# A change to a kernel

A Trainium2 kernel in raw Bass. Each change is traced through the code before it is run; then its result is given, and at the end why.

## The inputs

The reference program's inputs, by name, type and shape:

~~~text
x: float32 [8, 256, 144]
cond_1152: float32 [8, 144]
L0_cond_w_mod: float32 [144, 864]
L0_cond_b_mod: float32 [864]
L0_cond_w_qkv: float32 [144, 432]
L0_cond_b_qkv: float32 [432]
L0_cond_g_q: float32 [9]
L0_cond_g_k: float32 [9]
L0_cond_w_proj: float32 [144, 144]
L0_cond_b_proj: float32 [144]
L0_cond_w1: float32 [144, 576]
L0_cond_b1: float32 [576]
L0_cond_w2: float32 [576, 144]
L0_cond_b2: float32 [144]
~~~

## The kernel

This version passes the check below. Parts that the changes do not touch are left out, as marked.

~~~python
from contextlib import ExitStack
import concourse.bass as bass
from concourse import mybir
F32 = mybir.dt.float32
F16 = mybir.dt.float16
I32 = mybir.dt.int32
ACT = mybir.ActivationFunctionType
ALU = mybir.AluOpType
AX = mybir.AxisListType
ds = bass.ds
B, N, H = 8, 256, 144
NH, HD = 16, 9
MLP = 4 * H
P = 128
I = N // P
QKV = 3 * H
EPS = 1e-6
JG = 4
SLOT = 32
NC = 4
CW = H // NC
KR = 3 * CW + 2
HT = H // 2
FT = 120
NF = 5
FW = [FT, FT, FT, FT, MLP - 4 * FT]
U = 8
XS, WS = 2.0 ** 4, 2.0 ** 8
QS = 2.0 ** 12
# ... lines 30 to 37 stand in the diff
    def after(self, b, name):
        return b * len(self.names) + (self.names.index(name) + 1)
class Prep:
    def __init__(self, sem, tag):
        self.pool = Steps(sem(tag + "_pool"), "z0 z1 za xm")
        self.gain = Steps(sem(tag + "_gain"), "sh qg")
        self.dve = Steps(sem(tag + "_dve"), "ssum n1 n2 rstd kn qn khi klo qhi qlo kT qT")
        self.x = Steps(sem(tag + "_x"), "xhi xlo xT")
        self.act = Steps(sem(tag + "_act"), "sq raw ln y0")
        self.pe = Steps(sem(tag + "_pe"), "kT qT")
        self.qkv = Steps(sem(tag + "_qkv"), "qkv")
        self.xpe = Steps(sem(tag + "_xpe"), "xT")
class Stats:
    def __init__(self, sem, tag, tiles):
        self.tiles = tiles
        self.of = slice(tiles.start, tiles.stop)
        self.bn = sem(tag + "_bn")
        self.act = Steps(sem(tag + "_ln"), "ln y0")
        self.root = Steps(sem(tag + "_root"), "n1 n2 rstd")
def build(nc, x, cT, w_mod, b_mod, w_qkv, g_q, g_k, w_proj, b_proj, w1, w2, b2, ident, lo_rows, out):
    with ExitStack() as ctx:
        def sb(name, shape, dt=F32):
            return ctx.enter_context(nc.sbuf_tensor(name, shape, dt))
        def sem(name):
            return ctx.enter_context(nc.semaphore(name))
        id32 = sb("id32", [P, P])
        id16 = sb("id16", [P, P], F16)
        lo_row = sb("lo_row", [KR, 1])
        eps = sb("eps", [P, 1])
        c_sb = sb("c_sb", [HT, 2, B])
# ... lines 68 to 74 stand in the diff
        mbc = sb("mbc", [P, B, MODS * H])
        gqk = sb("gqk", [P, 2, HD])
# ... lines 77 to 86 left out
        wq_m = sb("wq_m", [KR, NC, 2 * NH])
        wq_h = sb("wq_h", [KR, NC, QKV], F16)
# ... lines 89 to 95 stand in the diff
        ly = sb("ly", [P, B * I])
        y0 = sb("y0", [P, B * I])
        nt = sb("nt", [P, B * I])
        rstd = sb("rstd", [P, B * I])
# ... lines 100 to 103 left out
        xT = sb("xT", [KR, NC, N], F16)
# ... lines 105 to 117 left out
        kT = [sb(f"kT{i}", [P, JG, N], F16) for i in range(2)]
# ... lines 119 to 123 left out
        pTs = sb("pTs", [P, NP, 4 * N])
        pT = [pTs[:, i, :].rearrange("p (g n) -> p g n", g=4) for i in range(NP)]
        wm_sb = pTs[0:HT].rearrange("p i n -> p (i n)")[:, 0:12 * H].rearrange("p (h n) -> p h n", h=2)
# ... lines 127 to 139 stand in the diff
        nt2 = sb("nt2", [P, B * I])
        minus_half = sb("minus_half", [P, T])
# ... lines 142 to 148 left out
        hT, zT, yo = [], [], []
# ... lines 150 to 158 left out
        w1_f = late[0:KR, at // 2:at // 2 + NC * MLP].rearrange("p (c n) -> p c n", c=NC)
        w1_h = late[0:KR, at - NC * MLP // 2:at].bitcast(F16).rearrange("p (c n) -> p c n", c=NC)
        ps_s = ctx.enter_context(nc.psum_tensor("ps_s", [P, 4, 512], F32))
        ps_o = ctx.enter_context(nc.psum_tensor("ps_o", [P, 2, 512], F32))
# ... lines 163 to 169 stand in the diff
        zeroed = sem("zeroed")
        ones_set = sem("ones_set")
# ... lines 172 to 178 stand in the diff
        set_act = Steps(sem("set_act"), "c_e")
        set_pe = sem("set_pe")
        pre = Prep(sem, "pre")
        gen_pe = sem("gen_pe")
        gen_max = sem("gen_max")
# ... lines 184 to 198 stand in the diff
        ln2_T = Steps(sem("ln2_T"), "zT0 zT1")
        stat2 = sem("stat2")
        root_dve = Steps(sem("root_dve"), "n1 n2 rstd")
# ... lines 202 to 208 stand in the diff
        fin_dve = Steps(sem("fin_dve"), "yg0 yo0 yg1 yo1")
        stored = [sem(f"stored{i}") for i in range(2)]
# ... lines 211 to 216 stand in the diff
            return S is prep and (not isinstance(b, int) or b > 0)
        def two_before(b):
            return not isinstance(b, int) or b > 1
        def needs_max(eng):
            eng.wait_ge(set_dve.sem, set_dve.after(0, "flag"))
            return eng.value_load(flag[0:1, 0:1], min_val=0, max_val=1)
        @block.sync
        def _(sp):
            sp.dma_start(c_sb[:], cT).then_inc(ld_c, 16)
            sp.dma_start(wm_sb, w_mod).then_inc(ld_wm, 16)
            sp.dma_start(id32[:], ident).then_inc(ld_id, 16)
            sp.dma_start(xall[:], x.rearrange("b (p i) c -> p b (i c)", i=I)).then_inc(ld_x, 16)
# ... lines 229 to 241 stand in the diff
                             yo[k % 2]).then_inc(stored[k % 2], 16)
            for n in range(2):
                sp.wait_ge(fin_dve.sem, fin_dve.after(NB - 1, f"yo{n}"))
                sp.dma_start(out[B - 2 + n].rearrange("(p i) c -> p (i c)", i=I),
                             yo[(NB - 1) % 2][:, n, :]).then_inc(stored[(NB - 1) % 2], 16)
            sp.wait_ge(stored[0], 16 * (NB // 2))
            sp.wait_ge(stored[1], 16 * (NB // 2 + 1))
        @block.gpsimd
        def _(pool):
# ... lines 251 to 259 left out
            for i in range(2):
                nc.gpsimd.memset(v[i][:, :, :, HD:HD + 1], 1.0 / UNSCALE).then_inc(ones_set, 1)
# ... lines 262 to 267 stand in the diff
                nc.gpsimd.tensor_tensor(z[:], z[:], rstd[:, ds(b * I, I)].unsqueeze(2).broadcast_to([P, I, H]),
                                        ALU.mult).then_inc(S.pool.sem, 1)
            def modulate(b, S):
# ... lines 271 to 275 left out
                nc.gpsimd.tensor_tensor(xa[:], z[:], mb(b, A1), ALU.mult).then_inc(S.pool.sem, 1)
                pool.wait_ge(S.pool.sem, S.pool.after(b, "za"))
# ... lines 278 to 285 stand in the diff
                nc.gpsimd.tensor_copy(qst[:, :, 3 * HD:3 * HD + 3],
                                      shift[:, ds(b, 1), :].rearrange("p o (t s) -> p (o t) s", s=3)
# ... lines 288 to 291 left out
                nc.gpsimd.tensor_tensor(qg[:], qn[:], gbc[:].rearrange("p (o h) d -> p o (h d)", o=1)
                                        .broadcast_to([P, I, H]), ALU.mult).then_inc(S.gain.sem, 1)
            def v_slots(b, par):
                pool.wait_ge(prep.act.sem, prep.act.after(b, "raw"))
                if two_before(b):
                    pool.wait_ge(summed, (b - 1) * U)
                nc.gpsimd.tensor_copy(v[par][:, :, :, 0:HD],
                                      raw[:, :, 2 * H:3 * H].rearrange("p i (h d) -> p i h d", d=HD)).then_inc(v_in, 1)
            with pool.If(needs_max(pool) == 1):
                pool.wait_ge(first_stats.root.sem, first_stats.root.after(0, "rstd"))
                pool.wait_ge(gen_stats.root.sem, gen_stats.root.after(0, "rstd"))
# ... lines 303 to 310 left out
            pool.wait_ge(first_stats.root.sem, first_stats.root.after(0, "rstd"))
# ... lines 312 to 314 left out
            modulate(1, prep)
# ... lines 316 to 344 stand in the diff
            iteration(B - 3, 1, norms=False)
# ... lines 346 to 352 stand in the diff
                return mbc[:, 2 * k:2 * k + 2, r * H:(r + 1) * H].unsqueeze(2).broadcast_to([P, 2, I, H])
            def modulate2(k):
# ... lines 355 to 357 left out
                nc.gpsimd.tensor_tensor(by_batch(z2a), by_batch(z2), m2(k, A2), ALU.mult).then_inc(ln2_mod.sem, 1)
                pool.wait_ge(ln2_mod.sem, ln2_mod.after(k, "za"))
# ... lines 360 to 372 stand in the diff
            nc.gpsimd.tensor_tensor(y2[:, EARLY:], ly2[:, EARLY:], minus_half[:], ALU.pow).then_inc(root_pool, 1)
            modulate2(3)
        @block.scalar
        def _(act):
            act.dma_start(gqk[:, 0, :], g_q.rearrange("(o c) -> o c", o=1).broadcast_to([P, HD])).then_inc(ld_g, 16)
            act.dma_start(gqk[:, 1, :], g_k.rearrange("(o c) -> o c", o=1).broadcast_to([P, HD])).then_inc(ld_g, 16)
            act.preload_act_table_set("natural_log_exp_and_others")
# ... lines 380 to 387 stand in the diff
                nc.scalar.activation(ly[:, S.of], mv[:, S.of, 1], ACT.Ln, bias=eps[:, 0:1]).then_inc(S.act.sem, 1)
# ... lines 389 to 391 left out
            def squares(b, S):
# ... lines 393 to 395 left out
                nc.scalar.activation(sq[:], ps_x[:, :, 0:2 * H], ACT.Square, scale=UNSCALE / 3.0).then_inc(S.act.sem, 1)
            def raw_out(b, S):
# ... lines 398 to 400 left out
                nc.scalar.activation(raw[:], ps_x[:, :, 0:QKV], ACT.Copy).then_inc(S.act.sem, 1)
# ... lines 402 to 406 left out
                    act.wait_ge(S.dve.sem, S.dve.after(b - 1, "rstd"))
# ... lines 408 to 420 left out
            def exponentials(n, u):
                act.wait_ge(scored, n * U + u + 1)
                if is_later(n) or u >= NP:
                    act.wait_ge(summed, n * U + (u - NP + 1))
# ... lines 425 to 433 stand in the diff
                act.wait_ge(root_act.sem, root_act.after(0, "ln"))
                nc.scalar.activation(y2[:, 0:EARLY], ly2[:, 0:EARLY], ACT.Exp, scale=-0.5).then_inc(root_act.sem, 1)
            def iteration(n, par, first=False, makes=True, ahead=True):
                exponentials(n, 0)
                if makes:
# ... lines 439 to 468 stand in the diff
                    if k >= 2:
                        act.wait_ge(y_pe, 2 * (k - 1))
                    nc.scalar.activation(hT[k % 2][0:FW[f], f, :], ps_s[0:FW[f], (NF * k + f) % 4, :],
                                         ACT.Gelu_apprx_tanh, scale=UNSCALE).then_inc(gelued, 1)
        @block.vector
        def _(dve):
            D = set_dve
# ... lines 476 to 481 stand in the diff
            nc.vector.reciprocal(c_s[:], c_e[:]).then_inc(D.sem, 1)
            done("c2")
            nc.vector.tensor_tensor(c_s[:], c_s[:], c_sb[:], ALU.mult).then_inc(D.sem, 1)
            dve.wait_ge(ld_g, 32)
            nc.vector.tensor_tensor(gp[:], gqk[:, 0, :], gqk[:, 1, :], ALU.mult).then_inc(D.sem, 1)
            done("gp")
            nc.vector.tensor_scalar(gneg[:], gp[:], -1.0, None, ALU.mult).then_inc(D.sem, 1)
            done("gneg")
            nc.vector.tensor_tensor(gabs[:], gp[:], gneg[:], ALU.max).then_inc(D.sem, 1)
            done("gabs")
            nc.vector.tensor_reduce(gmax[:], gabs[:], AX.X, ALU.max).then_inc(D.sem, 1)
            done("gmax")
            nc.vector.tensor_scalar(gsafe[:], gmax[:], 1e-30, None, ALU.max).then_inc(D.sem, 1)
            done("gsafe")
            nc.vector.reciprocal(ginv[:], gsafe[:]).then_inc(D.sem, 1)
# ... lines 497 to 499 left out
            nc.vector.tensor_scalar(escale[:], gsafe[:], 1.0 / (3.0 * QS * QS), None, ALU.mult).then_inc(D.sem, 1)
            nc.vector.tensor_scalar(flagf[:], gmax[:], SAFE_BOUND / 3.0, None, ALU.is_gt).then_inc(D.sem, 1)
            done("flagf")
            nc.vector.tensor_copy(flag[:], flagf[:]).then_inc(D.sem, 1)
            xi = xall[:].rearrange("p b (i c) -> p (b i) c", i=I)
            def x_stats(S):
                for t in S.tiles:
                    nc.vector.bn_stats(bst[:, t, :], xi[:, t, :]).then_inc(S.bn, 1)
            def x_aggregate(S):
                dve.wait_ge(S.bn, len(S.tiles))
                for t in S.tiles:
                    nc.vector.bn_aggr(mv[:, t, :], bst[:, t, :]).then_inc(S.bn, 1)
            def x_newton(S):
                dve.wait_ge(S.act.sem, S.act.after(0, "y0"))
                newton(nc, dve, S.root, 0, nt[:, S.of], y0[:, S.of], mv[:, S.of, 1], rstd[:, S.of])
            dve.wait_ge(ld_x, 16)
            x_stats(first_stats)
# ... lines 517 to 523 stand in the diff
            m3 = mod[:].rearrange("b (a k h) -> b a k h", a=2, k=3)
# ... lines 525 to 531 stand in the diff
            nc.vector.tensor_reduce(wq_m[:], wh, AX.X, ALU.add).then_inc(D.sem, 1)
            x_newton(first_stats)
            done("mean")
            nc.vector.scalar_tensor_tensor(wh, wq_m[:].unsqueeze(3).broadcast_to([KR, NC, 2 * NH, HD]), -1.0 / HD, wh,
                                           ALU.mult, ALU.add).then_inc(D.sem, 1)
            done("centred")
            nc.vector.tensor_scalar(wq_h[:], wq_f, WS, lo_row[:, 0:1], ALU.mult, ALU.mult).then_inc(D.sem, 1)
            done("wq_h")
            nc.vector.scalar_tensor_tensor(wq[:], wq_f, WS, wq_h[:], ALU.mult, ALU.subtract).then_inc(D.sem, 1)
            def stack(b, S):
                dve.wait_ge(S.pool.sem, S.pool.after(b, "xm"))
                if is_later(b, S):
                    dve.wait_ge(S.xpe.sem, S.xpe.after(b - 1, "xT"))
                xc = xm[:].rearrange("p i (c w) -> p (i c) w", w=CW)
                slots = xst[:, :, 0:3 * CW].rearrange("p t (s w) -> p t s w", w=CW)
                if not is_later(b, S):
                    dve.wait_ge(ones_set, 6)
                nc.vector.tensor_copy(slots[:, :, 0:3:2, :], xc.unsqueeze(2).broadcast_to([P, I * NC, 2, CW])
# ... lines 550 to 556 stand in the diff
                nc.vector.tensor_copy(xT[:], bank[0:KR]).then_inc(S.x.sem, 1)
            def sums(b, S):
                dve.wait_ge(S.act.sem, S.act.after(b, "sq"))
                nc.vector.tensor_reduce(ssum[:], sq[:].rearrange("p i (h d) -> p (i h) d", d=HD), AX.X, ALU.add
                                        ).then_inc(S.dve.sem, 1)
            def norm_qk(b, S):
                dve.wait_ge(S.act.sem, S.act.after(b, "y0"))
                newton(nc, dve, S.dve, b, qnt[:], qy0[:], ssum[:], qrs[:])
                dve.wait_ge(S.dve.sem, S.dve.after(b, "rstd"))
# ... lines 566 to 575 left out
                    dve.wait_ge(S.pe.sem, S.pe.after(b - 1, "kT"))
# ... lines 577 to 583 left out
            def split_q(b, S):
                dve.wait_ge(S.gain.sem, S.gain.after(b, "qg"))
                qh = qg[:].rearrange("p i (h d) -> p (i h) d", d=HD)
                slots = qst[:, :, 0:3 * HD].rearrange("p t (s d) -> p t s d", d=HD)
                nc.vector.tensor_copy(slots[:, :, 0:3:2, :], qh.unsqueeze(2).broadcast_to([P, I * NH, 2, HD])
                                      ).then_inc(S.dve.sem, 1)
                dve.wait_ge(S.dve.sem, S.dve.after(b, "qhi"))
                nc.vector.tensor_tensor(slots[:, :, 1, :], qh, slots[:, :, 0, :], ALU.subtract).then_inc(S.dve.sem, 1)
            def k_out(b, S, par):
                dve.wait_ge(S.pe.sem, S.pe.after(b, "kT"))
# ... lines 594 to 616 left out
            with dve.If(needs_max(dve) == 1):
# ... lines 618 to 620 left out
                dve.wait_ge(gen_stats.root.sem, gen_stats.root.after(0, "rstd"))
# ... lines 622 to 632 left out
            stack(0, prep)
            xT_out(0, prep)
# ... lines 635 to 641 stand in the diff
            split_q(0, prep)
# ... lines 643 to 645 left out
            def normalise(n):
                dve.wait_ge(post_pe.sem, post_pe.after(n, "otok"))
                ot = ps_x[:].rearrange("p i (h s) -> p (i h) s", s=SLOT)
                nc.vector.reciprocal(rden[:], ot[:, :, HD]).then_inc(post_dve.sem, 1)
                dve.wait_ge(post_dve.sem, post_dve.after(n, "rden"))
                nc.vector.tensor_tensor(o_tok[:], ot[:, :, 0:HD], rden[:].unsqueeze(2).broadcast_to([P, I * NH, HD]),
# ... lines 652 to 697 stand in the diff
            iteration(B - 2, 0, ahead=False)
            def standardise2(k):
                if k:
                    dve.wait_ge(ln2_mod.sem, ln2_mod.after(k - 1, "za"))
                xk = xall[:, 2 * k:2 * k + 2, :].rearrange("p b (i c) -> p (b i) c", i=I)
                for t in range(T):
                    nc.vector.tensor_scalar(z2[:, t, :], xk[:, t, :], mv2[:, T * k + t, 0:1],
                                            rstd2[:, T * k + t:T * k + t + 1],
                                            ALU.subtract, ALU.mult).then_inc(ln2_z.sem, 1)
            def stack2(k):
# ... lines 708 to 715 left out
                nc.vector.tensor_tensor(slots[:, :, 1, :], zc, slots[:, :, 0, :], ALU.subtract).then_inc(ln2_parts.sem, 1)
            def zT_out(k):
                for h in range(2):
                    dve.wait_ge(ln2_pe.sem, ln2_pe.after(k, f"zT{h}"))
                    if k >= 2:
# ... lines 721 to 727 stand in the diff
                dve.wait_ge(stat2, tiles.stop)
                r = slice(tiles.start, tiles.stop)
# ... lines 730 to 736 stand in the diff
                        dve.wait_ge(fin_dve.sem, fin_dve.after(k - 1, f"yo{n}"))
                    b = 2 * k + n
                    nc.vector.tensor_tensor(yg[:, n, :].rearrange("p (i c) -> p i c", i=I),
                                            ps_o[:, n, 0:I * H].rearrange("p (i c) -> p i c", i=I), mb(b, GM),
                                            ALU.mult).then_inc(fin_dve.sem, 1)
                    dve.wait_ge(fin_dve.sem, fin_dve.after(k, f"yg{n}"))
                    if k >= 2:
                        dve.wait_ge(stored[k % 2], 16 * (k // 2))
# ... lines 745 to 755 stand in the diff
            nc.vector.scalar_tensor_tensor(w1s[:], w1_f, WS, w1_h, ALU.mult, ALU.subtract).then_inc(w1_made, 1)
            projected(B - 2)
# ... lines 758 to 773 stand in the diff
            dve.wait_ge(root_pool, 2)
# ... lines 775 to 781 stand in the diff
            zT_out(3)
# ... lines 783 to 785 left out
        def _(pe):
            pe.wait_ge(ld_wm, 16)
            pe.wait_ge(set_dve.sem, set_dve.after(0, "c_s"))
            for a in range(2):
                for h in range(2):
                    mm = nc.tensor.matmul(ps_s[0:B, a, 0:3 * H], c_s[:, h, :], wm_sb[:, h, a * 3 * H:(a + 1) * 3 * H],
# ... lines 792 to 798 stand in the diff
                        tr = nc.tensor.transpose(bank[0:KR, c, i * P:(i + 1) * P], xst[:, i * NC + c, 0:KR], id16[:])
                tr.then_inc(S.xpe.sem, 1)
            def make_qkv(b, S):
                pe.wait_ge(S.x.sem, S.x.after(b, "xT"))
                for i in range(I):
                    for c in range(NC):
                        mm = nc.tensor.matmul(ps_x[:, i, 0:QKV], xT[:, c, i * P:(i + 1) * P], wq[:, c, :],
                                              start=(c == 0), stop=(c == NC - 1))
                mm.then_inc(S.qkv.sem, 1)
# ... lines 808 to 825 left out
            with pe.If(needs_max(pe) == 1):
                with pe.Fori(0, B) as b:
# ... lines 828 to 834 left out
                    for m in range(I * NH // 2):
# ... lines 836 to 838 left out
                        for g in range(2):
                            j, rows = 2 * (m % 8 // 4) + g, row_group(m % 4)
                            mm = nc.tensor.matmul(ps_x[:, m % 2, g * N:(g + 1) * N], qT[0][rows, j, i * P:(i + 1) * P],
                                                  kT[0][rows, j, :], start=True, stop=True)
                        mm.then_inc(gen_pe, 1)
# ... lines 844 to 850 stand in the diff
            def scores(n, u, par):
                hp, i = divmod(u, 2)
                if u == 0:
                    pe.wait_ge(prep.dve.sem, prep.dve.after(n, "qT"))
                if is_later(n) or u >= 2:
                    pe.wait_ge(exped, n * U + (u - 1))
                for half in range(2):
                    for a in range(2):
                        j, rows = 2 * (hp // 2) + half, row_group(2 * (hp % 2) + a)
                        mm = nc.tensor.matmul(ps_s[:, 2 * (u % 2) + a, half * N:(half + 1) * N],
                                              kT[par][rows, j, i * P:(i + 1) * P], qT[par][rows, j, :],
                                              start=True, stop=True)
                mm.then_inc(scored, 1)
            def values(n, u, par):
                j, i = divmod(u, 2)
# ... lines 866 to 880 stand in the diff
                        tr = nc.tensor.transpose(ot[:, i, j // 2, j % 2], oT[par][:, j, i * P:(i + 1) * P], id32[:])
                tr.then_inc(post_pe.sem, 1)
            def transpose_o_tok(n):
                pe.wait_ge(post_dve.sem, post_dve.after(n, "o"))
                ov = o_tok[:].rearrange("p (i h) d -> p i (h d)", i=I)
                for c in range(2):
                    for i in range(I):
                        tr = nc.tensor.transpose(ps_x[0:HT, 0, c * N + i * P:c * N + (i + 1) * P],
                                                 ov[:, i, c * HT:(c + 1) * HT], id32[:])
                tr.then_inc(post_pe.sem, 1)
            def project(n):
# ... lines 892 to 952 stand in the diff
            iteration(B - 2, 0, ahead=False)
# ... lines 954 to 963 left out
            def hidden(k, tiles):
                pe.wait_ge(ln2_T.sem, ln2_T.after(k, "zT1"))
                for f in tiles:
# ... lines 967 to 969 left out
                    for c in range(NC):
                        mm = nc.tensor.matmul(ps_s[0:FW[f], m % 4, :], w1s[:, c, f * FT:f * FT + FW[f]], zT[k % 2][:, c, :],
                                              start=(c == 0), stop=(c == NC - 1))
# ... lines 973 to 991 stand in the diff
            values(n, 1, par)
            scores(n, 3, par)
            values(n, 2, par)
# ... lines 995 to 1004 left out
            pe.wait_ge(gated, B - 1)
# ... lines 1006 to 1008 left out
            pe.wait_ge(exped, B * U)
            hidden(0, range(0, 2))
            transpose_o(n, par)
            hidden(0, range(2, 4))
# ... lines 1013 to 1019 stand in the diff
            mlp_out(0, range(1, 2))
            for k in range(1, NB):
                hidden(k, range(NF))
# ... lines 1023 to 1025 left out
def newton(nc, dve, steps, b, t, y, var, result):
    nc.vector.scalar_tensor_tensor(t, y, HALF_STEP, y, ALU.mult, ALU.mult).then_inc(steps.sem, 1)
    dve.wait_ge(steps.sem, steps.after(b, "n1"))
    nc.vector.scalar_tensor_tensor(t, var, EPS, t, ALU.add, ALU.mult).then_inc(steps.sem, 1)
    dve.wait_ge(steps.sem, steps.after(b, "n2"))
    nc.vector.scalar_tensor_tensor(result, t, 1.5, y, ALU.add, ALU.mult).then_inc(steps.sem, 1)
# ... lines 1032 to 1075 left out
~~~

## The check

Each version is built for the chip and then run in the instruction-level simulator with its race detector on. The run must end, and the outputs must be finite and agree with the reference within bounds. A version can fail by a data race, a semaphore race, a deadlock, NaN or inf, wrong values, a read of memory that it has not written, or a refusal by the build. The simulator fills memory that was never written with NaN and refuses most reads of bytes that still belong to an earlier tile.

## Change 1, to the kernel above

~~~diff
--- before.py
+++ after.py
@@ -30,8 +30,8 @@
 UNSCALE = 1.0 / (XS * WS)
 SAFE_BOUND = 60.0
 HALF_STEP = -0.5
-MODS = 8
-A1, A2, B1, B2, GA, GM, GAB, GMB = range(MODS)
+MODS = 6
+A1, A2, B1, B2, GA, GM = range(MODS)
 class Steps:
     def __init__(self, sem, names):
         self.sem, self.names = sem, names.split()
@@ -68,7 +68,6 @@
         c_e = sb("c_e", [HT, 2, B])
         c_s = sb("c_s", [HT, 2, B])
         bm_sb = sb("bm_sb", [B, 6 * H])
-        bias2 = sb("bias2", [B, 2, H])
         mod = sb("mod", [B, 6 * H])
         mrow = sb("mrow", [B, MODS, H])
         mod_rows = nc.dram_tensor("mod_rows", [B, MODS * H], F32).ap()
@@ -89,7 +88,7 @@
         wq = sb("wq", [KR, NC, QKV], F16)
         w1s = sb("w1s", [KR, NC, MLP], F16)
         w2_sb = sb("w2_sb", [FT, NF, H])
-        wp_sb = sb("wp_sb", [HT, 2, H])
+        wp_sb = sb("wp_sb", [HT + 1, 2, H])
         xall = sb("xall", [P, B, I * H])
         bst = sb("bst", [P, B * I, 6])
         mv = sb("mv", [P, B * I, 2])
@@ -127,13 +126,11 @@
         oT = [sb(f"oT{i}", [P, JG, N]) for i in range(2)]
         rden = sb("rden", [P, I * NH])
         o_tok = sb("o_tok", [P, I * NH, HD])
-        o_ch = sb("o_ch", [HT, 2, N])
+        o_ch = sb("o_ch", [HT + 1, 2, N])
         xt = sb("xt", [P, I, H])
         NB = B // 2
         T = 2 * I
         EARLY = (NB - 1) * T
-        bst2 = sb("bst2", [P, I, 6])
-        x1 = sb("x1", [P, I, H])
         mv2 = sb("mv2", [P, B * I, 2])
         ly2 = sb("ly2", [P, B * I])
         y2 = sb("y2", [P, B * I])
@@ -163,7 +160,7 @@
         ps_x = ctx.enter_context(nc.psum_tensor("ps_x", [P, 2, 512], F32))
         def bank16(i, c=4):
             return ps_x[:, i, :].bitcast(F16).rearrange("p (c n) -> p c n", c=c)
-        first_o = ps_o[:, 0, :].bitcast(F16).rearrange("p (c n) -> p c n", c=NC)
+        x_bank = ps_o[:, 0, :].bitcast(F16).rearrange("p (c n) -> p c n", c=NC)
         ld_c, ld_wm, ld_x, ld_wq, ld_id, ld_g, ld_w, ld_w1, ld_b = (
             sem(s) for s in "ld_c ld_wm ld_x ld_wq ld_id ld_g ld_w ld_w1 ld_b".split())
         rows_out = sem("rows_out")
@@ -172,7 +169,7 @@
         mod_bc = [sem(f"mod_bc{b}") for b in range(B)]
         w1_made = sem("w1_made")
         set_dve = Steps(sem("set_dve"), "eps c1 c2 c_s gp gneg gabs gmax gsafe ginv gbc escale flagf flag "
-                        "id16 mod mA mB mG mGB mean centred wq_h wq")
+                        "id16 mod mA mB mG mean centred wq_h wq")
         first_stats = Stats(sem, "first_stats", range(2 * I))
         rest_stats = Stats(sem, "rest_stats", range(2 * I, B * I))
         gen_stats = Stats(sem, "gen_stats", range(2 * I, B * I))
@@ -184,15 +181,17 @@
         gen_dve = Steps(sem("gen_dve"), "s0 hi r1 mid r2 lo")
         prep = Prep(sem, "prep")
         v_in = sem("v_in")
-        biased = sem("biased")
         scored = sem("scored")
         exped = sem("exped")
         summed = sem("summed")
         o_out = sem("o_out")
         post_pe = Steps(sem("post_pe"), "otok och proj")
-        post_dve = Steps(sem("post_dve"), "rden o och x1 bn0 bn1 bs")
+        post_dve = Steps(sem("post_dve"), "rden o och")
+        res_dve = Steps(sem("res_dve"), "x1 bn0 bn1")
         gated = sem("gated")
-        kept = sem("kept")
+        b2_row = sem("b2_row")
+        o_ones = sem("o_ones")
+        h_ones = sem("h_ones")
         ln2_z = Steps(sem("ln2_z"), "z0 z1 z2 z3")
         ln2_mod = Steps(sem("ln2_mod"), "za zm")
         ln2_parts = Steps(sem("ln2_parts"), "zhi zlo")
@@ -202,7 +201,6 @@
         root_act = Steps(sem("root_act"), "ln y0")
         root_pool = sem("root_pool")
         ln2_pe = Steps(sem("ln2_pe"), "zT0 zT1")
-        res_pool = sem("res_pool")
         hid_pe = sem("hid_pe")
         gelued = sem("gelued")
         y_pe = sem("y_pe")
@@ -211,6 +209,8 @@
         block = ctx.enter_context(nc.Block())
         def xb(b):
             return xall[:, ds(b, 1), :].rearrange("p o (i c) -> p (o i) c", i=I)
+        def proj_bank(n):
+            return ps_o[:, 0, :] if n < B - 2 else ps_x[:, 1, :]
         def mb(b, k):
             return mbc[:, ds(b, 1), k * H:(k + 1) * H].broadcast_to([P, I, H])
         def is_later(b, S=prep):
@@ -229,13 +229,16 @@
             sp.dma_start(wq_f, w_qkv).then_inc(ld_wq, 16)
             sp.dma_start(lo_row[:], lo_rows).then_inc(ld_wq, 16)
             sp.dma_start(w2_sb[:], w2).then_inc(ld_w, 16)
-            sp.dma_start(wp_sb[:], w_proj).then_inc(ld_w, 16)
-            sp.wait_ge(set_dve.sem, set_dve.after(0, "mGB"))
+            sp.dma_start(wp_sb[0:HT], w_proj).then_inc(ld_w, 16)
+            sp.dma_start(wp_sb[HT:HT + 1, 0, :], b_proj.rearrange("(o c) -> o c", o=1)).then_inc(ld_w, 16)
+            sp.wait_ge(set_dve.sem, set_dve.after(0, "mG"))
             sp.dma_start(mod_rows, mrow[:].rearrange("b m h -> b (m h)")).then_inc(rows_out, 16)
             sp.wait_ge(rows_out, 16)
             for b in range(B):
                 sp.dma_start(mbc[:, b, :], mod_rows[b:b + 1, :].broadcast_to([P, MODS * H])).then_inc(mod_bc[b], 16)
             sp.dma_start(w1_f, w1).then_inc(ld_w1, 16)
+            sp.wait_ge(ld_w, 48)
+            sp.dma_start(w2_sb[FW[-1]:FW[-1] + 1, NF - 1, :], b2.rearrange("(o c) -> o c", o=1)).then_inc(b2_row, 16)
             for k in range(NB - 1):
                 sp.wait_ge(fin_dve.sem, fin_dve.after(k, "yo1"))
                 sp.dma_start(out[2 * k:2 * k + 2].rearrange("b (p i) c -> p b (i c)", i=I),
@@ -262,6 +265,12 @@
             def standardise(b, S):
                 if is_later(b, S):
                     pool.wait_ge(S.pool.sem, S.pool.after(b - 1, "za"))
+                if S is prep:
+                    for i in range(I):
+                        t = b * I + i
+                        nc.gpsimd.tensor_scalar(z[:, i, :], xall[:, b, i * H:(i + 1) * H], mv[:, t, 0:1], rstd[:, t:t + 1],
+                                                ALU.subtract, ALU.mult).then_inc(S.pool.sem, 1)
+                    return
                 nc.gpsimd.tensor_tensor(z[:], xb(b), mv[:, ds(b * I, I), 0:1].broadcast_to([P, I, H]),
                                         ALU.subtract).then_inc(S.pool.sem, 1)
                 pool.wait_ge(S.pool.sem, S.pool.after(b, "z0"))
@@ -278,8 +287,6 @@
                 if is_later(b, S):
                     pool.wait_ge(S.x.sem, S.x.after(b - 1, "xlo"))
                 nc.gpsimd.tensor_tensor(xm[:], xa[:], mb(b, B1), ALU.add).then_inc(S.pool.sem, 1)
-            def bias_in(b):
-                nc.gpsimd.tensor_tensor(xb(b), xb(b), mb(b, GAB), ALU.add).then_inc(biased, 1)
             def gains(b, S):
                 if is_later(b, S):
                     pool.wait_ge(S.pe.sem, S.pe.after(b - 1, "qT"))
@@ -316,29 +323,20 @@
             pool.wait_ge(ones_set, 6)
             v_slots(0, 0)
             gains(0, prep)
-            bias_in(0)
-            bias_in(1)
             pool.wait_ge(rest_stats.root.sem, rest_stats.root.after(0, "rstd"))
             standardise(2, prep)
             modulate(2, prep)
-            bias_in(2)
-            def keep(n):
-                pool.wait_ge(post_dve.sem, post_dve.after(n, "x1"))
-                nc.gpsimd.tensor_copy(xb(n), x1[:]).then_inc(kept, 1)
-            def iteration(n, par, keeps=True, norms=True):
+            def iteration(n, par, norms=True):
                 v_slots(n + 1, 1 - par)
                 gains(n + 1, prep)
                 if norms:
                     standardise(n + 3, prep)
                     modulate(n + 3, prep)
-                    bias_in(n + 3)
-                if keeps:
-                    keep(n - 2)
-            iteration(0, 0, keeps=False)
+            iteration(0, 0)
             for b in range(4, B):
                 pool.wait_ge(mod_bc[b], 16)
-            iteration(1, 1, keeps=False)
-            with pool.Fori(1, 2) as it:
+            iteration(1, 1)
+            for it in range(1, 2):
                 iteration(it * 2, 0)
                 iteration(it * 2 + 1, 1)
             iteration(B - 4, 0)
@@ -346,7 +344,6 @@
             iteration(B - 2, 0, norms=False)
             pool.wait_ge(ld_w1, 16)
             nc.gpsimd.tensor_scalar(w1_h, w1_f, WS, lo_row[:, 0:1], ALU.mult, ALU.mult).then_inc(w1_made, 1)
-            keep(B - 3)
             def by_batch(t):
                 return t.rearrange("p (b i) c -> p b i c", i=I)
             def m2(k, r):
@@ -360,13 +357,9 @@
                 if k:
                     pool.wait_ge(ln2_parts.sem, ln2_parts.after(k - 1, "zlo"))
                 nc.gpsimd.tensor_tensor(by_batch(z2m), by_batch(z2a), m2(k, B2), ALU.add).then_inc(ln2_mod.sem, 1)
-                xk = xall[:, 2 * k:2 * k + 2, :].rearrange("p b (i c) -> p b i c", i=I)
-                nc.gpsimd.tensor_tensor(xk, xk, m2(k, GMB), ALU.add).then_inc(res_pool, 1)
             modulate2(0)
-            keep(B - 2)
             modulate2(1)
             modulate2(2)
-            keep(B - 1)
             pool.wait_ge(stat2, B * I)
             nc.gpsimd.tensor_scalar(ly2[:, EARLY:], mv2[:, EARLY:, 1], EPS, None, ALU.add).then_inc(root_pool, 1)
             pool.wait_ge(root_pool, 1)
@@ -380,8 +373,6 @@
             act.wait_ge(ld_c, 16)
             nc.scalar.activation(c_e[:], c_sb[:], ACT.Exp, scale=-1.0).then_inc(set_act.sem, 1)
             act.dma_start(bm_sb[:], b_mod.rearrange("(o c) -> o c", o=1).broadcast_to([B, 6 * H])).then_inc(ld_b, 16)
-            act.dma_start(bias2[:, 0, :], b_proj.rearrange("(o c) -> o c", o=1).broadcast_to([B, H])).then_inc(ld_b, 16)
-            act.dma_start(bias2[:, 1, :], b2.rearrange("(o c) -> o c", o=1).broadcast_to([B, H])).then_inc(ld_b, 16)
             act.wait_ge(set_dve.sem, set_dve.after(0, "eps"))
             def x_roots(S):
                 act.wait_ge(S.bn, 2 * len(S.tiles))
@@ -425,9 +416,10 @@
                 nc.scalar.activation(pT[u % NP].rearrange("p g n -> p (g n)"),
                                      ps_s[:, 2 * (u % 2):2 * (u % 2) + 2, :].rearrange("p a n -> p (a n)"),
                                      ACT.Exp, scale=escale[:, 0:1]).then_inc(exped, 1)
-            def output(n, j, par):
-                act.wait_ge(summed, n * U + (2 * j + 2))
-                nc.scalar.activation(oT[par][:, j, :], ps_o[:, j % 2, 0:N], ACT.Copy).then_inc(o_out, 1)
+            def output(n, pair, par):
+                act.wait_ge(summed, n * U + 4 * (pair + 1))
+                nc.scalar.activation(oT[par][:, 2 * pair:2 * pair + 2, :].rearrange("p j n -> p (j n)"), ps_o[:, 1, :],
+                                     ACT.Copy).then_inc(o_out, 1)
             def early_roots():
                 act.wait_ge(stat2, EARLY)
                 nc.scalar.activation(ly2[:, 0:EARLY], mv2[:, 0:EARLY, 1], ACT.Ln, bias=eps[:, 0:1]).then_inc(root_act.sem, 1)
@@ -439,30 +431,28 @@
                     squares(n + 1, prep)
                     raw_out(n + 1, prep)
                 if not first:
-                    output(n - 1, 3, 1 - par)
+                    output(n - 1, 1, 1 - par)
                 if makes:
                     roots(n + 1, prep)
                 exponentials(n, 1)
+                exponentials(n, 2)
+                exponentials(n, 3)
                 if not makes:
                     early_roots()
-                exponentials(n, 2)
+                exponentials(n, 4)
                 output(n, 0, par)
-                exponentials(n, 3)
-                exponentials(n, 4)
-                output(n, 1, par)
                 exponentials(n, 5)
                 exponentials(n, 6)
-                output(n, 2, par)
                 exponentials(n, 7)
             iteration(0, 0, first=True)
-            with act.Fori(0, (B - 4) // 2) as it:
+            for it in range((B - 4) // 2):
                 iteration(it * 2 + 1, 1)
                 iteration(it * 2 + 2, 0)
             iteration(B - 3, 1)
             iteration(B - 2, 0, ahead=False)
             iteration(B - 1, 1, makes=False, ahead=False)
             act.preload_act_table_set("gelu_apprx_tanh_and_others")
-            output(B - 1, 3, 1)
+            output(B - 1, 1, 1)
             for k in range(NB):
                 for f in range(NF):
                     act.wait_ge(hid_pe, NF * k + f + 1)
@@ -476,6 +466,8 @@
             def done(name):
                 dve.wait_ge(D.sem, D.after(0, name))
             nc.vector.memset(eps[:], EPS).then_inc(D.sem, 1)
+            nc.vector.memset(o_ch[64:HT + 1], 1.0).then_inc(o_ones, 1)
+            nc.vector.memset(hT[0][FW[-1]:FW[-1] + 1, NF - 1, :], 1.0).then_inc(h_ones, 1)
             dve.wait_ge(set_act.sem, set_act.after(0, "c_e"))
             nc.vector.tensor_scalar(c_e[:], c_e[:], 1.0, None, ALU.add).then_inc(D.sem, 1)
             done("c1")
@@ -517,7 +509,7 @@
             dve.wait_ge(ld_id, 16)
             nc.vector.tensor_copy(id16[:], id32[:]).then_inc(D.sem, 1)
             dve.wait_ge(set_pe, 1)
-            dve.wait_ge(ld_b, 48)
+            dve.wait_ge(ld_b, 16)
             nc.vector.tensor_tensor(mod[:].rearrange("b (a n) -> b a n", a=2), ps_s[0:B, 0:2, 0:3 * H],
                                     bm_sb[:].rearrange("b (a n) -> b a n", a=2), ALU.add).then_inc(D.sem, 1)
             done("mod")
@@ -525,7 +517,6 @@
             nc.vector.tensor_scalar(mrow[:, A1:A1 + 2, :], m3[:, :, 1, :], 1.0, XS, ALU.add, ALU.mult).then_inc(D.sem, 1)
             nc.vector.tensor_scalar(mrow[:, B1:B1 + 2, :], m3[:, :, 0, :], XS, None, ALU.mult).then_inc(D.sem, 1)
             nc.vector.tensor_copy(mrow[:, GA:GA + 2, :], m3[:, :, 2, :]).then_inc(D.sem, 1)
-            nc.vector.tensor_tensor(mrow[:, GAB:GAB + 2, :], m3[:, :, 2, :], bias2[:], ALU.mult).then_inc(D.sem, 1)
             x_aggregate(first_stats)
             dve.wait_ge(ld_wq, 32)
             wh = wq_f[:, :, 0:2 * H].rearrange("p c (h d) -> p c h d", d=HD)
@@ -550,7 +541,7 @@
                                       ).then_inc(S.x.sem, 1)
                 dve.wait_ge(S.x.sem, S.x.after(b, "xhi"))
                 nc.vector.tensor_tensor(slots[:, :, 1, :], xc, slots[:, :, 0, :], ALU.subtract).then_inc(S.x.sem, 1)
-            def xT_out(b, S, bank=bank16(1)):
+            def xT_out(b, S, bank=x_bank):
                 dve.wait_ge(S.xpe.sem, S.xpe.after(b, "xT"))
                 if is_later(b, S):
                     dve.wait_ge(S.qkv.sem, S.qkv.after(b - 1, "qkv"))
@@ -635,7 +626,7 @@
             x_stats(rest_stats)
             stack(1, prep)
             sums(0, prep)
-            xT_out(1, prep, first_o)
+            xT_out(1, prep)
             x_aggregate(rest_stats)
             norm_qk(0, prep)
             split_k(0, prep)
@@ -652,46 +643,45 @@
                                         ALU.mult).then_inc(post_dve.sem, 1)
             def channels(n):
                 dve.wait_ge(post_pe.sem, post_pe.after(n, "och"))
-                nc.vector.tensor_copy(o_ch[:], ps_x[0:HT, 0, :].rearrange("p (c n) -> p c n", c=2)).then_inc(post_dve.sem, 1)
+                nc.vector.tensor_copy(o_ch[0:HT], ps_x[0:HT, 0, :].rearrange("p (c n) -> p c n", c=2)).then_inc(post_dve.sem, 1)
             def projected(n):
                 dve.wait_ge(post_pe.sem, post_pe.after(n, "proj"))
-                nc.vector.tensor_tensor(xt[:], ps_x[:, 1, 0:I * H].rearrange("p (i c) -> p i c", i=I), mb(n, GA),
+                nc.vector.tensor_tensor(xt[:], proj_bank(n)[:, 0:I * H].rearrange("p (i c) -> p i c", i=I), mb(n, GA),
                                         ALU.mult).then_inc(gated, 1)
             def residual(n):
                 dve.wait_ge(gated, n + 1)
-                dve.wait_ge(biased, n + 1)
-                dve.wait_ge(kept, n)
-                nc.vector.tensor_tensor(x1[:], xb(n), xt[:], ALU.add).then_inc(post_dve.sem, 1)
-                dve.wait_ge(post_dve.sem, post_dve.after(n, "x1"))
+                nc.vector.tensor_tensor(xb(n), xb(n), xt[:], ALU.add).then_inc(res_dve.sem, 1)
+                dve.wait_ge(res_dve.sem, res_dve.after(n, "x1"))
                 for i in range(I):
-                    nc.vector.bn_stats(bst2[:, i, :], x1[:, i, :]).then_inc(post_dve.sem, 1)
-                dve.wait_ge(post_dve.sem, post_dve.after(n, "bn1"))
-                nc.vector.tensor_copy(bst[:, ds(n * I, I), :], bst2[:]).then_inc(post_dve.sem, 1)
+                    nc.vector.bn_stats(bst[:, n * I + i, :], xall[:, n, i * H:(i + 1) * H]).then_inc(res_dve.sem, 1)
             def iteration(n, par, first=False, makes=True, ahead=True):
+                if ahead and not first:
+                    stack(n + 2, prep)
                 if makes:
                     sums(n + 1, prep)
-                if ahead:
+                if ahead and first:
                     stack(n + 2, prep)
+                if n >= 2:
+                    projected(n - 2)
                 if makes:
                     norm_qk(n + 1, prep)
                 if not first:
                     normalise(n - 1)
                 if makes:
                     split_k(n + 1, prep)
-                if makes:
-                    split_q(n + 1, prep)
-                if ahead:
-                    xT_out(n + 2, prep)
                 if not first:
                     channels(n - 1)
                 if makes:
+                    split_q(n + 1, prep)
                     k_out(n + 1, prep, 1 - par)
                     q_out(n + 1, prep, 1 - par)
-                if not first:
-                    projected(n - 1)
-                    residual(n - 1)
+                if ahead:
+                    xT_out(n + 2, prep)
+                if n >= 2:
+                    residual(n - 2)
+            dve.wait_ge(o_ones, 1)
             iteration(0, 0, first=True)
-            with dve.Fori(0, (B - 4) // 2) as it:
+            for it in range((B - 4) // 2):
                 iteration(it * 2 + 1, 1)
                 iteration(it * 2 + 2, 0)
             iteration(B - 3, 1)
@@ -721,7 +711,7 @@
                         dve.wait_ge(hid_pe, NF * (k - 1))
                     nc.vector.tensor_copy(zT[k % 2][:, 2 * h:2 * h + 2, :], bank16(h, 2)[0:KR]).then_inc(ln2_T.sem, 1)
             def aggregate(tiles):
-                dve.wait_ge(post_dve.sem, post_dve.after((tiles.stop - 1) // I, "bs"))
+                dve.wait_ge(res_dve.sem, res_dve.after((tiles.stop - 1) // I, "bn1"))
                 for t in tiles:
                     nc.vector.bn_aggr(mv2[:, t, :], bst[:, t, :]).then_inc(stat2, 1)
             def roots(part, tiles):
@@ -730,7 +720,6 @@
                 newton(nc, dve, root_dve, part, nt2[:, r], y2[:, r], mv2[:, r, 1], rstd2[:, r])
                 dve.wait_ge(root_dve.sem, root_dve.after(part, "rstd"))
             def final(k):
-                dve.wait_ge(res_pool, k + 1)
                 for n in range(2):
                     dve.wait_ge(y_pe, 2 * k + n + 1)
                     if k:
@@ -745,11 +734,12 @@
                     nc.vector.tensor_tensor(yo[k % 2][:, n, :], yg[:, n, :], xall[:, b, :], ALU.add
                                             ).then_inc(fin_dve.sem, 1)
             early, late_tiles = range(EARLY), range(EARLY, B * I)
+            projected(B - 3)
+            normalise(B - 2)
+            residual(B - 3)
             aggregate(early)
-            normalise(B - 2)
             dve.wait_ge(root_act.sem, root_act.after(0, "y0"))
             roots(0, early)
-            dve.wait_ge(kept, 2)
             standardise2(0)
             channels(B - 2)
             dve.wait_ge(w1_made, 1)
@@ -758,16 +748,15 @@
             stack2(0)
             residual(B - 2)
             zT_out(0)
-            dve.wait_ge(kept, 4)
             standardise2(1)
             normalise(B - 1)
             stack2(1)
             channels(B - 1)
-            dve.wait_ge(kept, 6)
             standardise2(2)
             projected(B - 1)
             residual(B - 1)
             dve.wait_ge(w1_made, 2)
+            nc.vector.memset(hT[1][FW[-1]:FW[-1] + 1, NF - 1, :], 1.0).then_inc(h_ones, 1)
             zT_out(1)
             stack2(2)
             aggregate(late_tiles)
@@ -775,7 +764,6 @@
             roots(1, late_tiles)
             final(0)
             zT_out(2)
-            dve.wait_ge(kept, B)
             standardise2(3)
             stack2(3)
             final(1)
@@ -792,7 +780,7 @@
                                           start=(h == 0), stop=(h == 1))
             mm.then_inc(set_pe, 1)
             pe.wait_ge(set_dve.sem, set_dve.after(0, "wq"))
-            def transpose_x(b, S, bank=bank16(1)):
+            def transpose_x(b, S, bank=x_bank):
                 pe.wait_ge(S.x.sem, S.x.after(b, "xlo"))
                 for c in range(NC):
                     for i in range(I):
@@ -844,7 +832,7 @@
                 pe.wait_ge(gen_dve.sem, gen_dve.after(B - 1, "lo"))
             transpose_x(0, prep)
             make_qkv(0, prep)
-            transpose_x(1, prep, first_o)
+            transpose_x(1, prep)
             qkv_used(0, prep)
             transpose_k(0, prep)
             transpose_q(0, prep)
@@ -866,15 +854,15 @@
                 if u == 0:
                     pe.wait_ge(v_in, n + 1)
                 pe.wait_ge(exped, n * U + (u + 1))
-                if i == 0 and (is_later(n) or j >= 2):
-                    pe.wait_ge(o_out, n * JG + (j - 1))
+                if u % 4 == 0 and n * 2 + u // 4 > 0:
+                    pe.wait_ge(o_out, n * 2 + u // 4)
                 for g in range(4):
                     h = 8 * (j // 2) + 4 * (g % 2) + 2 * (j % 2) + g // 2
-                    mm = nc.tensor.matmul(ps_o[SLOT * g:SLOT * (g + 1), j % 2, 0:N], v[par][:, i, h, :],
+                    mm = nc.tensor.matmul(ps_o[SLOT * g:SLOT * (g + 1), 1, (j % 2) * N:(j % 2 + 1) * N], v[par][:, i, h, :],
                                           pT[u % NP][:, g, :], start=(i == 0), stop=(i == I - 1))
                 mm.then_inc(summed, 1)
             def transpose_o(n, par):
-                pe.wait_ge(o_out, (n + 1) * JG)
+                pe.wait_ge(o_out, (n + 1) * 2)
                 ot = ps_x[:].rearrange("p i (jp g0 rp g1 s) -> p i jp rp g1 g0 s", jp=2, g0=2, rp=2, g1=2)
                 for i in range(I):
                     for j in range(JG):
@@ -892,61 +880,57 @@
                 pe.wait_ge(post_dve.sem, post_dve.after(n, "och"))
                 for i in range(I):
                     for c in range(2):
-                        mm = nc.tensor.matmul(ps_x[:, 1, i * H:(i + 1) * H], o_ch[:, c, i * P:(i + 1) * P], wp_sb[:, c, :],
+                        k = HT + 1 - c
+                        mm = nc.tensor.matmul(proj_bank(n)[:, i * H:(i + 1) * H], o_ch[0:k, c, i * P:(i + 1) * P], wp_sb[0:k, c, :],
                                               start=(c == 0), stop=(c == 1))
                 mm.then_inc(post_pe.sem, 1)
             def iteration(n, par, first=False, makes=True, ahead=True):
                 if not first:
                     values(n - 1, 7, 1 - par)
                 scores(n, 1, par)
-                values(n, 0, par)
+                if n >= 2:
+                    project(n - 2)
                 scores(n, 2, par)
                 if makes:
                     qkv_used(n + 1, prep)
                 if not first:
                     transpose_o(n - 1, 1 - par)
+                values(n, 0, par)
+                if ahead:
+                    if n >= 2:
+                        pe.wait_ge(gated, n - 1)
+                    transpose_x(n + 2, prep)
                 values(n, 1, par)
                 scores(n, 3, par)
                 values(n, 2, par)
+                scores(n, 4, par)
                 if not first:
                     transpose_o_tok(n - 1)
-                if ahead:
-                    transpose_x(n + 2, prep)
-                scores(n, 4, par)
                 values(n, 3, par)
                 scores(n, 5, par)
                 if makes:
-                    if ahead:
-                        pe.wait_ge(prep.x.sem, prep.x.after(n + 2, "xT"))
-                    else:
-                        pe.wait_ge(post_dve.sem, post_dve.after(n - 1, "o"))
                     transpose_k(n + 1, prep)
                 values(n, 4, par)
+                scores(n, 6, par)
                 if makes:
                     if not first:
                         pe.wait_ge(post_dve.sem, post_dve.after(n - 1, "och"))
                     transpose_q(n + 1, prep)
-                scores(n, 6, par)
-                if not first:
-                    if makes:
-                        pe.wait_ge(prep.dve.sem, prep.dve.after(n + 1, "kT"))
-                    project(n - 1)
                 values(n, 5, par)
                 scores(n, 7, par)
                 if makes:
                     scores(n + 1, 0, 1 - par)
+                values(n, 6, par)
                 if ahead:
-                    if not first:
-                        pe.wait_ge(gated, n)
                     pe.wait_ge(prep.dve.sem, prep.dve.after(n + 1, "qT"))
                     make_qkv(n + 2, prep)
-                values(n, 6, par)
-            pe.wait_ge(ld_w, 32)
+            pe.wait_ge(ld_w, 48)
+            pe.wait_ge(o_ones, 1)
             pe.wait_ge(prep.dve.sem, prep.dve.after(0, "qT"))
             make_qkv(1, prep)
             scores(0, 0, 0)
             iteration(0, 0, first=True)
-            with pe.Fori(0, (B - 4) // 2) as it:
+            for it in range((B - 4) // 2):
                 iteration(it * 2 + 1, 1)
                 iteration(it * 2 + 2, 0)
             iteration(B - 3, 1)
@@ -973,19 +957,23 @@
                     mm.then_inc(hid_pe, 1)
             def mlp_out(k, batches=range(2)):
                 pe.wait_ge(gelued, NF * (k + 1))
+                if k < 2:
+                    pe.wait_ge(h_ones, k + 1)
+                    pe.wait_ge(b2_row, 16)
                 for n in batches:
                     if k:
                         pe.wait_ge(fin_dve.sem, fin_dve.after(k - 1, f"yg{n}"))
                     for i in range(I):
                         t = n * I + i
                         for f in range(NF):
-                            mm = nc.tensor.matmul(ps_o[:, n, i * H:(i + 1) * H], hT[k % 2][0:FW[f], f, t * P:(t + 1) * P],
-                                                  w2_sb[0:FW[f], f, :], start=(f == 0), stop=(f == NF - 1))
+                            r = FW[f] + (f == NF - 1)
+                            mm = nc.tensor.matmul(ps_o[:, n, i * H:(i + 1) * H], hT[k % 2][0:r, f, t * P:(t + 1) * P],
+                                                  w2_sb[0:r, f, :], start=(f == 0), stop=(f == NF - 1))
                     mm.then_inc(y_pe, 1)
             n, par = B - 1, 1
             values(n - 1, 7, 1 - par)
             scores(n, 1, par)
-            pe.wait_ge(gated, n - 1)
+            project(n - 2)
             values(n, 0, par)
             scores(n, 2, par)
             transpose_o(n - 1, 1 - par)
@@ -1013,7 +1001,7 @@
             transpose_o_tok(n)
             hidden(0, range(4, NF))
             project(n)
-            pe.wait_ge(o_out, B * JG)
+            pe.wait_ge(o_out, B * 2)
             mlp_out(0, range(0, 1))
             pe.wait_ge(gated, B)
             transpose_z(1)
~~~

### Trace

1. Hunks in diff order.
 - Constants: MODS 8→6. `bias2`, `bst2`, `x1` go; `wp_sb` and `o_ch` grow to 73 rows.
 - PSUM: `x_bank` = ps_o bank 0 for every x transpose. `proj_bank(n)` = ps_o bank 0 for n<6, else ps_x bank 1. Attention sums all go to ps_o bank 1, two column halves.
 - Semaphores: `mGB`, `biased`, `kept`, `res_pool` go; `res_dve`, `b2_row`, `o_ones`, `h_ones` come. `post_dve` has 3 names.
 - SP: b_proj into wp_sb row 72, b2 into w2_sb row 96.
 - Pool: per-tile `standardise`; `bias_in`, `keep` and the GMB add go. Loops become Python loops.
 - ACT: bias loads go; two `output` calls per batch; iteration reordered.
 - DVE: two memsets, a third later; projected/residual lag two batches; tail reordered.
 - PE: K=73 and K=97 matmuls; project moves to iteration n+2; waits follow.

2. Bias rows. HT=72 and FW[-1]=576-480=96. ld_w receives w2, wp and b_proj, 48 in all. SP waits 48 before it overwrites row 96 of w2_sb, so the two writes of that row are ordered. PE waits 48 before iteration 0 and `b2_row` 16 in `mlp_out`. In `project`, c=0 uses 73 rows and c=1 uses 72, so the bias at `wp_sb[HT:HT+1, 0, :]` enters once and row 72 of half 1 is never read. `final` multiplies by GM after the matmul, which equals the former GM·b2 term; GA likewise. The values agree.

3. Ones rows. `o_ch[64:HT+1]` starts at partition 64 and covers 9 rows; `channels` rewrites 0:72 after DVE's `wait_ge(o_ones, 1)`, leaving row 72 at 1. PE waits o_ones too. `hT[i][96:97]` starts on a quadrant. Gelu writes rows 0:96 for f=4, so row 96 survives later k. h_ones is 1 for k=0 and 2 for k=1.

4. Does an hT memset land on staging? `w1_f` begins at `at // 2`, and `w1_h` ends at `at`, so both lie in the upper half of `late`. The memset of hT[1] stands after `dve.wait_ge(w1_made, 2)`, when both conversions are finished. hT[0] is set at the start; its definition and any alias of `late` are in left-out lines 142 to 158. No printed line writes it before gelu. This remains a residual uncertainty.

5. Counters. `mG` is still followed by `mean`, and one increment went with one name. ld_b has one remaining DMA, and the wait is 16. post_dve per batch is rden, o, och: 3 increments. post_pe must advance otok, och, proj: iteration 2 issues proj(0) before otok(1), iteration 3 proj(1) before otok(2), and the tail proj(5) before otok(6). Order holds. res_dve runs 0..4 in iterations 2..6, then 5, 6, 7.

6. ps_o bank 0, middle trip n=3. project(1) writes; DVE projected(1) reads; `pe.wait_ge(gated, n - 1)` waits 2, exactly that read; transpose_x(5) writes; xT_out(5) reads; make_qkv(5) waits xT(5) before iteration 4's project(2). In the prologue make_qkv(0) waits xT(0) before transpose_x(1), and make_qkv(1) waits xT(1) before transpose_x(2). No overlap.

7. Last trips: is project(5) ordered after projected(4) has read bank 0? Iteration 6 has no `ahead`, so no gated wait, and the former tail wait was replaced by `project(n - 2)`. project(5) waits och(5). DVE issues projected(4) before normalise(5) and channels(5); channels(5) increments och. The Trainium skill calls the VectorE queue strict FIFO, with a flush of the pipeline between operations. It warns that a same-engine read after write may still be stale, but this is a PSUM read finishing before a later instruction's completion increment, with several self-waited steps (newton, rden) between. The order therefore holds, although less explicitly than elsewhere.

8. ps_o bank 1. For n=0: u=0 no wait, u=4 waits o_out 1. For n=3: u=0 waits 6, u=4 waits 7. Output pair 0 waits summed 8n+4, pair 1 waits 8n+8. Does the `start` at u=2 destroy cols 0:N? The Trainium skill says it clears bits, not data, across the bank and written quadrants; j=0 ended at u=1, so nothing more accumulates there. Final o_out is 16, as `B * 2` asks. mlp_out bank 0 follows gated 7, beyond projected(5).

9. ps_x. transpose_o follows qkv_used. transpose_o_tok waits "o", so normalise has finished with both banks before transpose_k(n+1). transpose_q waits och. make_qkv waits qT, whose count includes kT. Projection no longer occupies bank 1 in the loop. project(6) and project(7) use bank 1, with gated 7 before the tail's later steps and gated 8 before transpose_z(1).

10. Deadlock, n=3. PE: values(2,7), scores(3,1), project(1), scores(3,2) need exp(2,7), och(1), exp(3,0). ACT: exp(3,0), squares, raw, output(2,1), roots(4), exp 1..4. PE's values(3,0) needs o_out 6, set by output(2,1). roots(4) needs DVE sums(4), before which stands stack(5); its xm(5) comes from Pool iteration 2, whose gains(3) needs only DVE iteration 2. exp(3,4) needs scores(3,4), before transpose_o_tok. output(3,0) needs values(3,3), after "o"(2), which DVE reaches after projected(1) and norm_qk(4). values(3,4) then needs o_out 7. DVE q_out precedes xT_out; PE takes scores(4,0) on qT and then make_qkv(5) on xT. No cycle.

11. Deadlock at the end. ACT iteration 7 runs exp 0..3 and then early_roots, needing stat2 12. DVE gets there through projected(5), normalise(6), residual(5), aggregate. PE gives project(5) after scores(7,1), transpose_o(6) after values(7,0) and scores(7,2); exp(7,3) needs scores(7,3), printed before the left-out tail lines. None waits for early_roots. What follows, lines 995 to 1004, is left out and unchanged; whichever later score or och it waits on, early_roots does not wait for it.

12. Shared SBUF. residual(n) writes xall after stack(n) waited xm(n), which follows Pool's read of xall. Both standardise instructions count as z0 and z1. bst rows are rewritten after x_aggregate, whose increments ACT waits for before the y0 that x_newton waits for. `bn_stats` waits x1. aggregate waits bn1 of batch 5, then 7. o_ch: channels(n-1) follows proj(n-2) through post_pe's count. xt is consumed by residual(n-2) before projected(n-1). The `kept` waits went with Pool's copy, and standardise2 now reads what residual wrote and waited on. Operands `mv[:, t, 0:1]` and `rstd[:, t:t + 1]` are fp32 SBUF scalars on GPSIMD, with no PSUM.

13. Weighing: no fault follows from the printed lines. The riskiest new access is project(5) into ps_o bank 0, closed by `post_dve.after(n, "och")` standing after projected(4) in DVE's queue. The early hT[0] memset is the second risk, since its storage is unseen. The forecast is a pass.

Verdict before the run: it passes the check (chance of passing: 77 in 100).

### Result

The version passed the check. It also gave the right result on a Trainium2 chip.

## Why change 1 passed

A near version failed with a data race:

~~~text
PsumBankConflict: PSUM bank conflict (core 0): Activation READ(ps_o) and the earlier PE WRITE(ps_o) both use PSUM bank 5, partitions 0-31, and nothing orders them: the earlier instruction is PE instruction #85 and engine Activation is only synchronized with PE instructions through #80.
Prior Instruction I-1940 :  PE Matmult wait:S[exped]>=3 out=[dt.float32@ps_o_set+768:[[1024, 32], [1, 256]]] in=[dt.float32@pTs_set+2048:[[4096, 128], [1, 256]], dt.float32@v0_set+64:[[1024, 128], [1, 32]]] start_tensor_calc=True stop_tensor_calc=False tile_size=(128, 32) tile_position=(0, 0) 
[cut]
~~~

From that version to this one (the hunks that bear on the fault; 8 others are left out):

~~~diff
--- before.py
+++ after.py
@@ -416,7 +417,8 @@
                                      ps_s[:, 2 * (u % 2):2 * (u % 2) + 2, :].rearrange("p a n -> p (a n)"),
                                      ACT.Exp, scale=escale[:, 0:1]).then_inc(exped, 1)
-            def output(n, j, par):
-                act.wait_ge(summed, n * U + (2 * j + 2))
-                nc.scalar.activation(oT[par][:, j, :], ps_o[:, 1, (j % 2) * N:(j % 2 + 1) * N], ACT.Copy).then_inc(o_out, 1)
+            def output(n, pair, par):
+                act.wait_ge(summed, n * U + 4 * (pair + 1))
+                nc.scalar.activation(oT[par][:, 2 * pair:2 * pair + 2, :].rearrange("p j n -> p (j n)"), ps_o[:, 1, :],
+                                     ACT.Copy).then_inc(o_out, 1)
             def early_roots():
                 act.wait_ge(stat2, EARLY)
@@ -430,18 +432,16 @@
                     raw_out(n + 1, prep)
                 if not first:
-                    output(n - 1, 3, 1 - par)
+                    output(n - 1, 1, 1 - par)
                 if makes:
                     roots(n + 1, prep)
                 exponentials(n, 1)
                 exponentials(n, 2)
-                output(n, 0, par)
                 exponentials(n, 3)
                 if not makes:
                     early_roots()
                 exponentials(n, 4)
-                output(n, 1, par)
+                output(n, 0, par)
                 exponentials(n, 5)
                 exponentials(n, 6)
-                output(n, 2, par)
                 exponentials(n, 7)
             iteration(0, 0, first=True)
@@ -855,6 +855,6 @@
                     pe.wait_ge(v_in, n + 1)
                 pe.wait_ge(exped, n * U + (u + 1))
-                if i == 0 and (is_later(n) or j >= 2):
-                    pe.wait_ge(o_out, n * JG + (j - 1))
+                if u % 4 == 0 and n * 2 + u // 4 > 0:
+                    pe.wait_ge(o_out, n * 2 + u // 4)
                 for g in range(4):
                     h = 8 * (j // 2) + 4 * (g % 2) + 2 * (j % 2) + g // 2
~~~

The likeliest break was PSUM bank 1 of `ps_o`, which now holds both column halves of the attention sums. The deciding rule, from the Trainium skill's PSUM page, is that two engines may not touch one bank and quadrant at once, even at different columns.

In the near version, `output` waited for only `2 * j + 2` sums and copied one half. PE's wait, `pe.wait_ge(o_out, n * JG + (j - 1))`, asks only for the read of the sum two before, so in no batch did j=1's write wait for j=0's read; in batch 0 its condition `if i == 0 and (is_later(n) or j >= 2)` skips it altogether. The message's PE write fits that: `wait:S[exped]>=3` is n=0, u=2, and `ps_o_set+768` is 512+256, the second half of bank 1. The Activation read is likely `output(0, 0)`; the message does not name its instruction.

In this version ACT waits `n * U + 4 * (pair + 1)`, so both halves are complete before one copy reads the whole bank. PE's first write of attention sums to the bank after a copy is at u=0 or 4, behind `pe.wait_ge(o_out, n * 2 + u // 4)`: count 1 at (0,4), 2 at (1,0). Reads and writes of the bank therefore alternate.

The kernel before the change put the halves in separate banks, `ps_o[..., j % 2, 0:N]`. That kept j=1's write off j=0's read.

The trace in hindsight. The forecast was right. Step 8 decided it: its counts are the lines that order the bank, although its stated question was only about `start` clearing bits, and step 13 ranked bank 0 as riskier.

Step 10 is false where it says "gains(3) needs only DVE iteration 2": `gains` also waits `S.pe.after(b - 1, "qT")`, here PE's transpose_q(2) in iteration 1, so no cycle follows.

Step 4's placement of `w1_f` and `w1_h` and the hT[0] storage rested on left-out lines, as did step 11's tail. The pass settles both doubts for this run: no corrupted hT row and no deadlock appeared, on the simulator or the chip.

To carry over. When two accumulators are packed into the same quadrants of one PSUM bank to free another, check that each reader waits until every half in that bank is written, or that the write of a half not yet written waits for that read, and that the next write into any half waits for that read, the first batch's skipped waits included.
